# A change to a kernel

A Trainium2 kernel in Tile for eight cores. Each change is traced through the code before it is run; then its result is given, and at the end why.

## The inputs

From the reference program:

~~~python
kernel_name = 'mk_seq_preln_d1_jaxref_r4_77cb8c'
_drawn_inputs = setup_float32
def setup_float32(seed: int=0):
    np.random.seed(seed)
    _w = jnp.asarray
    def _L0_attn_setup():
        import jax, jax.numpy as jnp
        import numpy as np
        BLOCK = 64
        EPS = 1e-06
        def _silu(x):
            return x * jax.nn.sigmoid(x)
        key = jax.random.key(0)
        k1, k2, k3, k4 = jax.random.split(key, 4)
        embed_dim, hidden_dim = (512, 512)
        b, n, h = (2, 1024, 16)
        x = jax.random.normal(k1, (b, n, embed_dim), dtype=jnp.float32)
        slope_rate = jax.random.uniform(k2, (h, 1, 1), dtype=jnp.float32, minval=0.01, maxval=1.0)
        W_qkvu = jax.random.normal(k3, (4 * hidden_dim, embed_dim), dtype=jnp.float32) / np.sqrt(embed_dim)
        W_out = jax.random.normal(k4, (embed_dim, hidden_dim), dtype=jnp.float32) / np.sqrt(hidden_dim)
        return {'x': x, 'slope_rate': slope_rate, 'W_qkvu': W_qkvu, 'W_out': W_out}
    _L0_attn_in = _L0_attn_setup()
    def _L0_ffn_setup():
        import jax, jax.numpy as jnp
        import numpy as np
        HIDDEN = 512
        INTER = 1408
        B, S = (2, 512)
        def _ternary(key, shape):
            return jax.random.randint(key, shape, -1, 2).astype(jnp.float32)
        key = jax.random.key(0)
        ks = jax.random.split(key, 7)
        x = jax.random.normal(ks[0], (B, S, HIDDEN), dtype=jnp.float32)
        gate_w = _ternary(ks[1], (INTER, HIDDEN))
        up_w = _ternary(ks[2], (INTER, HIDDEN))
        down_w = _ternary(ks[3], (HIDDEN, INTER))
        gate_s = jax.random.uniform(ks[4], (INTER,), minval=0.01, maxval=0.1, dtype=jnp.float32)
        up_s = jax.random.uniform(ks[5], (INTER,), minval=0.01, maxval=0.1, dtype=jnp.float32)
        down_s = jax.random.uniform(ks[6], (HIDDEN,), minval=0.01, maxval=0.1, dtype=jnp.float32)
        return {'x': x, 'gate_w': gate_w, 'up_w': up_w, 'down_w': down_w, 'gate_s': gate_s, 'up_s': up_s, 'down_s': down_s}
    _L0_ffn_in = _L0_ffn_setup()
    _d = {'L0_attn_x': _L0_attn_in['x'], 'L0_attn_slope_rate': _L0_attn_in['slope_rate'], 'L0_attn_W_qkvu': _L0_attn_in['W_qkvu'], 'L0_attn_W_out': _L0_attn_in['W_out'], 'L0_ffn_gate_w': _L0_ffn_in['gate_w'], 'L0_ffn_up_w': _L0_ffn_in['up_w'], 'L0_ffn_down_w': _L0_ffn_in['down_w'], 'L0_ffn_gate_s': _L0_ffn_in['gate_s'], 'L0_ffn_up_s': _L0_ffn_in['up_s'], 'L0_ffn_down_s': _L0_ffn_in['down_s']}
    _x0 = _d['L0_attn_x']
    _d['L0_attn_x'] = jax.random.normal(jax.random.fold_in(jax.random.key(0), 1), (4, 1024, 512), dtype=_x0.dtype)
    del _x0
    return _d
def setup_float32(seed=0):
    import zlib
    import numpy as np
    out = dict(_drawn_inputs(seed))
    spreads = {}
    factors = {}
    for name, (base, spread) in spreads.items():
        noise = np.random.default_rng([zlib.crc32(name.encode()), seed]).standard_normal(out[name].shape)
        drawn = base * np.exp(spread * noise) if base else spread * noise
        out[name] = jnp.asarray(drawn.astype(out[name].dtype))
    for name, factor in factors.items():
        out[name] = (out[name] * factor).astype(out[name].dtype)
    return out
def setup_inputs():
    return {k: jnp.asarray(v).astype(jnp.bfloat16) for k, v in setup_float32(0).items()}
~~~

## The kernel

This version passes the check below.

~~~python
from contextlib import ExitStack
from concourse import bass, mybir
from concourse.libnrt import PhysicalAddress, logical_to_physical_core_id
from concourse.replica_groups import get_dma_mask_from_physical
BF = mybir.dt.bfloat16
F32 = mybir.dt.float32
ALU = mybir.AluOpType
ACT = mybir.ActivationFunctionType
POOL = mybir.EngineType.Pool
SP = mybir.EngineType.SP
ALL8 = ("core_a", "core_b", "hbm")
ARMS = 256
ENGINES = {mybir.EngineType.PE, mybir.EngineType.Activation, mybir.EngineType.DVE, POOL, SP}
def input_shard_spec():
    return {
        "L0_attn_x": (("core_a", "core_b"), "hbm", None),
        "L0_attn_W_out": (ALL8, None),
        "L0_ffn_gate_w": (None, ("core_b", "hbm")),
        "L0_ffn_up_w": (None, ("core_b", "hbm")),
        "L0_ffn_down_w": (ALL8, None),
        "L0_ffn_down_s": (ALL8,),
    }
def peer_of(arm, rank):
    logical = arm.logical - arm.logical % 8 + rank
    phys = logical_to_physical_core_id(logical, arm.node_id_4)
    return PhysicalAddress.from_phys(phys, arm.node_id_4)
def kernel(tc, ins, outs):
    nc = tc.nc
    out = outs[0]
    x_in = ins["L0_attn_x"]
    slope = ins["L0_attn_slope_rate"]
    wqkvu = ins["L0_attn_W_qkvu"]
    wout = ins["L0_attn_W_out"]
    gw, uw, dw = ins["L0_ffn_gate_w"], ins["L0_ffn_up_w"], ins["L0_ffn_down_w"]
    gs, us, ds_ = ins["L0_ffn_gate_s"], ins["L0_ffn_up_s"], ins["L0_ffn_down_s"]
    with ExitStack() as es:
        cp = es.enter_context(tc.sbuf_pool(name="const", bufs=1))
        wp = es.enter_context(tc.sbuf_pool(name="work", bufs=4))
        pp = es.enter_context(tc.psum_pool(name="pp", bufs=3))
        sp = es.enter_context(tc.psum_pool(name="sp", bufs=4))
        st = es.enter_context(tc.psum_pool(name="st", bufs=1))
        def ct(shape, dt, name, tag=None):
            return cp.tile(shape, dt, name=name, tag=tag or name)
        def ps(dt=F32, pool=pp):
            nm = {id(pp): "ps", id(sp): "sc"}[id(pool)]
            return pool.tile([128, 512 if dt == F32 else 1024], dt, name=nm, tag=nm)
        ev1 = ct([128, 8, 512], BF, "ev1")
        ev2 = ct([128, 8, 1664], BF, "ev2")
        ev3 = ct([128, 8, 704], BF, "ev3")
        mine1 = ct([128, 512], BF, "mine1")
        mine2 = ct([128, 1664], BF, "mine2")
        mine3 = ct([128, 704], BF, "mine3")
        sin = ct([128, 128], BF, "sin")
        pieces = [(0, 0, 512), (1, 0, 512), (2, 0, 512), (3, 0, 256), (3, 256, 256)]
        gath = [ct([128, 8, n], BF, f"gath{i}") for i, (_, _, n) in enumerate(pieces)]
        nc.gpsimd.memset(sin[:], 0.0)
        cc = es.enter_context(
            tc.collective(
                replica_groups=[list(range(8))],
                shared_outs=[ev1[:], ev2[:], ev3[:], sin[:]] + [g[:] for g in gath],
                sems=4 + len(pieces),
            )
        )
        s_w1, s_w2, s_w3, s_st, *s_g = cc.sems
        es.enter_context(tc.manual_schedule(engines=ENGINES))
        groups = "R p f -> S p R f"
        wz = ct([128, 512], BF, "wz")
        nc.vector.memset(wz[:], 0.0)
        pw = ps(pool=pp)
        def warm_pe(n):
            for _ in range(n):
                nc.tensor.matmul(pw[:], lhsT=wz[:, 0:128], rhs=wz[:], start=True, stop=True)
        warm_pe(9)
        nhalf = ct([128, 1], F32, "nhalf")
        nc.vector.memset(nhalf[:], -0.5)
        ones = ct([128, 1], BF, "ones")
        nc.vector.memset(ones[:], 1.0)
        warm = ct([128, 1], F32, "warm")
        nc.scalar.activation(warm[:], nhalf[:], ACT.Exp)
        xs = ct([128, 4, 512], BF, "xs")
        xv = x_in[0].rearrange("(t p) f -> p t f", p=128)
        wk_n = ct([128, 4, 512], BF, "wk_n")
        wq_n = ct([128, 4, 512], BF, "wq_n")
        qview = wqkvu[0:512, :].rearrange("(m p) f -> p m f", p=128)
        kview = wqkvu[512:1024, :].rearrange("(m p) f -> p m f", p=128)
        slh = ct([16, 1], BF, "slh")
        slb = ct([128, 16], BF, "slb")
        fd = ct([16, 256], BF, "fd")
        mask = ct([128, 16, 128], BF, "mask")
        dtab = ct([128, 4, 130], BF, "dtab")
        nc.sync.dma_start(slh[:], slope[:, :, 0])
        nc.sync.dma_start(xs[:, 0, :], xv[:, 0, :])
        nc.sync.dma_start(
            slb[:], slope[:, :, :].rearrange("h a b -> (h a b)").partition_broadcast(128)
        )
        nc.sync.dma_start(xs[:, 1, :], xv[:, 1, :])
        nc.sync.dma_start(wk_n[:, 0:2, :], kview[:, 0:2, :])
        nc.sync.dma_start(xs[:, 2:4, :], xv[:, 2:4, :])
        nc.sync.dma_start(wk_n[:, 2:4, :], kview[:, 2:4, :])
        dist = ct([16, 129], F32, "dist")
        nc.gpsimd.iota(dist[:], pattern=[[-1, 129]], base=128, channel_multiplier=0,
                       allow_small_or_imprecise_dtypes=True)
        nc.gpsimd.memset(fd[:, 129:256], 0.0)
        nslh = ct([16, 1], F32, "nslh")
        nc.vector.tensor_scalar_mul(nslh[:], slh[:], -1.0)
        nc.scalar.activation(fd[:, 0:129], dist[:], ACT.Exp, scale=nslh[:])
        fdd = tc.dram_tile([16, 256], BF, name="fdd")
        vu = ct([128, 512], BF, "vu")
        gu_n = ct([128, 11, 128], BF, "gu_n")
        wo_n = ct([64, 512], BF, "wo_n")
        dw_n = ct([64, 1408], BF, "dw_n")
        gus = ct([22, 128], BF, "gus")
        dsc = ct([64, 1], BF, "dsc")
        def load_mask(g0, g1):
            src = fdd[:]
            nc.sync.dma_start(
                mask[:, 4 * g0 : 4 * g1, :],
                bass.AP(src.tensor, src.offset + 4 * g0 * 256 + 1,
                        [[1, 128], [256, 4 * (g1 - g0)], [1, 128]]))
        for arm in tc.SwitchCoreId([SP], n=ARMS):
            r = arm.logical % 8
            nc.sync.dma_start(vu[:], wqkvu[1024 + r * 128 : 1152 + r * 128, :])
        nc.sync.dma_start(fdd[:], fd[:])
        nc.sync.dma_start(wq_n[:], qview)
        load_mask(0, 1)
        src = fdd[:]
        for j in range(4):
            nc.sync.dma_start(
                dtab[32 * j : 32 * j + 32, :, :],
                bass.AP(src.tensor, src.offset + j * 256, [[0, 32], [1024, 4], [1, 130]]))
        for arm in tc.SwitchCoreId([SP], n=ARMS):
            r = arm.logical % 8
            nc.sync.dma_start(gu_n[:], (gw if r < 4 else uw)[:, :].rearrange("(j p) f -> p j f", p=128))
        load_mask(1, 2)
        nc.sync.dma_start(wo_n[:], wout[:, :])
        load_mask(2, 4)
        nc.sync.dma_start(dsc[:], ds_[:].unsqueeze(1))
        nc.sync.dma_start(dw_n[:], dw[:, :])
        nc.sync.dma_start(gus[0:11, :], gs[:].rearrange("(j p) -> j p", p=128))
        nc.sync.dma_start(gus[11:22, :], us[:].rearrange("(j p) -> j p", p=128))
        ident = ct([128, 128], BF, "ident")
        nc.gpsimd.memset(ident[:], 0.0)
        nc.gpsimd.affine_select(
            out=ident[:], in_=ident[:], compare_op=ALU.not_equal, fill=1.0,
            base=0, pattern=[[-1, 128]], channel_multiplier=1,
        )
        lamh = ct([128, 16], F32, "lamh")
        lam = ct([128, 4, 4], F32, "lam")
        nc.scalar.activation(lamh[:], slb[:], ACT.Exp, scale=-128.0)
        def chunk_decay():
            nc.gpsimd.memset(lam[:, 0, :], 1.0)
            for j in range(4):
                sl_ = slice(32 * j, 32 * j + 32)
                nc.gpsimd.tensor_copy(
                    lam[sl_, 1, :], lamh[:].rearrange("p (g j) -> p j g", j=4)[sl_, j, :])
            for c in (2, 3):
                nc.gpsimd.tensor_tensor(lam[:, c, :], lam[:, c - 1, :], lam[:, 1, :], ALU.mult)
        warm2 = ct([128, 1], F32, "warm2")
        nc.scalar.activation(warm2[:], nhalf[:], ACT.Silu)
        def evac(eng, dst, src):
            if eng == "v":
                nc.vector.tensor_copy(dst, src)
            else:
                nc.scalar.copy(dst, src)
        def transpose4(src, dst, eng, pool=None):
            p = ps(BF, pool or pp)
            for k in range(4):
                nc.tensor.transpose(
                    p[:, k * 128 : k * 128 + 128], src[:, k * 128 : k * 128 + 128], ident[:]
                )
            evac(eng, dst, p[:, 0:512].rearrange("p (k f) -> p k f", k=4))
        def ln_stats(src):
            bn = wp.tile([128, 1, 6], F32, name="bn", tag="bn")
            nc.vector.bn_stats(bn[:, 0, :], src)
            return ln_final(bn)
        def ln_final(bn):
            mv = wp.tile([128, 2], F32, name="mv", tag="mv")
            rs = wp.tile([128, 1], F32, name="rs", tag="rs")
            nc.vector.bn_aggr(mv[:], bn[:])
            nc.gpsimd.tensor_scalar_add(rs[:], mv[:, 1:2], 1e-5)
            nc.gpsimd.tensor_tensor(rs[:], rs[:], nhalf[:], ALU.pow)
            return mv, rs
        def ln_apply(src, mv, rs):
            xn = wp.tile([128, 512], BF, name="xn", tag="xn")
            nc.vector.tensor_scalar(xn[:], src, mv[:, 0:1], rs[:], ALU.subtract, ALU.mult)
            return xn
        xTh = [ct([128, 4, 256], BF, f"xT{h}") for h in range(2)]
        def xT(k, t0, t1):
            return xTh[t0 // 2][:, k, (t0 % 2) * 128 : (t0 % 2 + t1 - t0) * 128]
        def xT_dst(t):
            return xTh[t // 2][:, :, (t % 2) * 128 : (t % 2 + 1) * 128]
        wkT = ct([128, 4, 512], BF, "wkT")
        wqT = ct([128, 4, 512], BF, "wqT")
        msl = [slice(m * 128, m * 128 + 128) for m in range(4)]
        s1 = [None] * 4
        s1[0] = ln_stats(xs[:, 0, :])
        s1[1] = ln_stats(xs[:, 1, :])
        xn0 = ln_apply(xs[:, 0, :], *s1[0])
        s1[2] = ln_stats(xs[:, 2, :])
        xn1 = ln_apply(xs[:, 1, :], *s1[1])
        s1[3] = ln_stats(xs[:, 3, :])
        xn2 = ln_apply(xs[:, 2, :], *s1[2])
        transpose4(wk_n[:, 0, :], wkT[:, :, msl[0]], "s", sp)
        warm_pe(2)
        transpose4(xn0, xT_dst(0), "s")
        transpose4(wk_n[:, 1, :], wkT[:, :, msl[1]], "s", sp)
        m1 = mine1[:].rearrange("p (k f) -> p k f", k=4)
        transpose4(vu, m1, "s")
        inc1 = cc.remote_dma_broadcast_einops(ev1[:], mine1[:], remote_sem=s_w1, repeat=groups)
        cc.wait_inc(s_w1, inc1, acquire=[ev1[:]])
        warm_pe(2)
        transpose4(xn1, xT_dst(1), "v")
        warm_pe(3)
        transpose4(wq_n[:, 0, :], wqT[:, :, msl[0]], "s", sp)
        xn3 = ln_apply(xs[:, 3, :], *s1[3])
        transpose4(xn2, xT_dst(2), "v")
        transpose4(wk_n[:, 2, :], wkT[:, :, msl[2]], "s", sp)
        transpose4(wk_n[:, 3, :], wkT[:, :, msl[3]], "s", sp)
        kT = ct([128, 4, 512], BF, "kT")
        qT = ct([128, 4, 512], BF, "qT")
        qd = ct([128, 4, 512], BF, "qd")
        uT = [ct([128, 4, 256], BF, f"uT{h}") for h in range(2)]
        vN = ct([128, 4, 512], BF, "vN")
        kd = ct([128, 4, 512], BF, "kd")
        def proj_mm(p, w, g, t0, t1):
            for k in range(4):
                nc.tensor.matmul(p[:, t0 * 128 : t1 * 128], lhsT=w[:, k, msl[g]],
                                 rhs=xT(k, t0, t1), start=k == 0, stop=k == 3)
        def proj(w, dst, g):
            p = ps()
            proj_mm(p, w, g, 0, 2)
            proj_mm(p, w, g, 2, 4)
            nc.scalar.activation(dst[:, g, :], p[:], ACT.Silu)
        def qdecay(g, eng=nc.gpsimd):
            eng.tensor_tensor(
                qd[:, g, :].rearrange("p (c m) -> p c m", c=4),
                qT[:, g, :].rearrange("p (c m) -> p c m", c=4),
                dtab[:, g, 127::-1].unsqueeze(1).to_broadcast([128, 4, 128]), ALU.mult)
        gusT = ct([128, 22], F32, "gusT")
        dsf = ct([64, 1], F32, "dsf")
        dd = ct([64, 64], BF, "dd")
        def share2():
            p = ps()
            for k in range(4):
                nc.tensor.matmul(p[:, k * 64 : k * 64 + 64], lhsT=wo_n[:, msl[k]],
                                 rhs=ident[0:64, 0:64], start=True, stop=True)
            nc.scalar.copy(mine2[:, 1408:1664], p[:, 0:256])
            for j0, j1 in ((0, 6), (6, 11)):
                p = ps(BF)
                for j in range(j0, j1):
                    nc.tensor.transpose(p[:, (j - j0) * 128 : (j - j0) * 128 + 128],
                                        gu_n[:, j, :], ident[:])
                nc.scalar.copy(mine2[:, j0 * 128 : j1 * 128], p[:, 0 : (j1 - j0) * 128])
            inc2 = cc.remote_dma_broadcast_einops(ev2[:], mine2[:], remote_sem=s_w2, repeat=groups)
            cc.wait_inc(s_w2, inc2, acquire=[ev2[:]])
        def ffn_scales():
            p = ps(BF)
            nc.tensor.transpose(p[:, 0:22], gus[:], ident[0:22, 0:22])
            nc.scalar.copy(gusT[:], p[:, 0:22])
        def share3():
            for j0, j1 in ((0, 8), (8, 11)):
                p = ps()
                for j in range(j0, j1):
                    nc.tensor.matmul(p[:, (j - j0) * 64 : (j - j0) * 64 + 64],
                                     lhsT=dw_n[:, j * 128 : j * 128 + 128],
                                     rhs=dd[:], start=True, stop=True)
                nc.scalar.copy(mine3[:, j0 * 64 : j1 * 64], p[:, 0 : (j1 - j0) * 64])
        def send3():
            inc3 = cc.remote_dma_broadcast_einops(ev3[:], mine3[:], remote_sem=s_w3, repeat=groups)
            cc.wait_inc(s_w3, inc3, acquire=[ev3[:]])
        P = [None] * 16
        def scores(g):
            banks = [ps(pool=sp) for _ in range(4)]
            for c in range(4):
                for j in range(4):
                    sl_ = slice(32 * j, 32 * j + 32)
                    nc.tensor.matmul(banks[j][:, msl[c]], lhsT=kT[sl_, g, msl[c]],
                                     rhs=qT[sl_, g, msl[c]], start=True, stop=True)
            for j in range(4):
                pt = cp.tile([128, 4, 128], BF, name="P", tag=f"P{4 * g + j}")
                src = banks[j][:].rearrange("p (c m) -> p c m", c=4)
                if j == 3:
                    raw = wp.tile([128, 4, 128], BF, name="raw", tag="raw", bufs=4)
                    nc.scalar.copy(raw[:], src)
                    src = raw[:]
                nc.vector.tensor_tensor(
                    pt[:], src, mask[:, 4 * g + j, ::-1].unsqueeze(1).to_broadcast([128, 4, 128]),
                    ALU.mult)
                P[4 * g + j] = pt
        def vproj(t):
            p = ps()
            for k in range(4):
                nc.tensor.matmul(p[:], lhsT=xT(k, t, t + 1), rhs=ev1[:, 0:4, msl[k]],
                                 start=k == 0, stop=k == 3)
            nc.scalar.copy(vN[:, t, :], p[:])
        kdT = ct([128, 4, 512], BF, "kdT")
        def kdecay(g):
            nc.gpsimd.tensor_tensor(
                kdT[:, g, :].rearrange("p (c m) -> p c m", c=4),
                kT[:, g, :].rearrange("p (c m) -> p c m", c=4),
                dtab[:, g, 1:129].unsqueeze(1).to_broadcast([128, 4, 128]), ALU.mult)
        def ktrans(t):
            p = ps(BF)
            for g in range(4):
                nc.tensor.transpose(p[:, msl[g]], kdT[:, g, msl[t]], ident[:])
            nc.scalar.copy(kd[:, t, :], p[:, 0:512])
        pk0, pq0, pk1 = ps(), ps(), ps()
        proj_mm(pk0, wkT, 0, 0, 2)
        transpose4(xn3, xT_dst(3), "v", sp)
        proj_mm(pq0, wqT, 0, 0, 2)
        proj_mm(pk1, wkT, 1, 0, 2)
        proj_mm(pk0, wkT, 0, 2, 4)
        nc.scalar.activation(kT[:, 0, :], pk0[:], ACT.Silu)
        proj_mm(pq0, wqT, 0, 2, 4)
        nc.scalar.activation(qT[:, 0, :], pq0[:], ACT.Silu)
        proj_mm(pk1, wkT, 1, 2, 4)
        nc.scalar.activation(kT[:, 1, :], pk1[:], ACT.Silu)
        del pk0, pq0, pk1
        def wtrans(w_n, w_t, m):
            transpose4(w_n[:, m, :], w_t[:, :, msl[m]], "v", pp)
        L = ct([128, 4, 128], F32, "L")
        fs = ct([128, 128], BF, "fs")
        tmp = ct([128, 128], F32, "tmp")
        def b3(a):
            return a.rearrange("p (g e) -> p g e", g=4)
        pa = st.tile([128, 4, 128], F32, name="st", tag="st")
        def states(c):
            for g in range(4):
                for j in range(4):
                    h = 4 * g + j
                    nc.tensor.matmul(
                        pa[32 * j : 32 * j + 32, c, g * 32 : g * 32 + 32],
                        lhsT=kd[:, c, h * 32 : h * 32 + 32], rhs=vN[:, c, h * 32 : h * 32 + 32],
                        start=True, stop=True)
        lam1 = lam[:, 1, :].unsqueeze(2).to_broadcast([128, 4, 32])
        def chain_mul(c):
            nc.vector.tensor_tensor(b3(tmp[:]), b3(L[:, c, :]), lam1, ALU.mult)
        def chain(c):
            if c == 0:
                nc.vector.tensor_copy(L[:, 1, :], pa[:, 0, :])
            else:
                dst = L[:, c + 1, :] if c < 3 else fs[:]
                nc.vector.tensor_tensor(dst, tmp[:], pa[:, c, :], ALU.add)
            if c < 3:
                chain_mul(c + 1)
        def uproj(half, g):
            p = ps()
            for k in range(4):
                nc.tensor.matmul(p[:, 0:256], lhsT=ev1[:, 4 + g, msl[k]], rhs=xTh[half][:, k, :],
                                 start=k == 0, stop=k == 3)
            nc.scalar.mul(uT[half][:, g, :], p[:, 0:256], 512.0 ** 0.5)
        wtrans(wq_n, wqT, 1)
        kdecay(0)
        kdecay(1)
        scores(0)
        proj(wkT, kT, 2)
        kdecay(2)
        proj(wkT, kT, 3)
        kdecay(3)
        proj(wqT, qT, 1)
        share2()
        nc.gpsimd.memset(L[:, 0, :], 0.0)
        chunk_decay()
        wtrans(wq_n, wqT, 2)
        wtrans(wq_n, wqT, 3)
        scores(1)
        proj(wqT, qT, 2)
        qdecay(0)
        qdecay(1)
        vproj(0)
        ktrans(0)
        ktrans(1)
        scores(2)
        qdecay(2)
        vproj(1)
        states(0)
        chain(0)
        ktrans(2)
        ktrans(3)
        vproj(2)
        states(1)
        chain(1)
        nc.gpsimd.tensor_copy(dsf[:], dsc[:])
        nc.gpsimd.tensor_scalar_mul(dd[:], ident[0:64, 0:64], dsf[:, 0:1])
        vproj(3)
        states(2)
        chain(2)
        uproj(0, 0)
        states(3)
        chain(3)
        for arm in tc.SwitchCoreId([POOL], n=ARMS):
            r = arm.logical % 8
            if r % 2 == 0:
                to = peer_of(arm, r + 1)
                cc.remote_dma(sin[:], fs[:], remote_sem=s_st, pid=to.pnc, routing_id=to.rid,
                              dma_engine_mask=get_dma_mask_from_physical(arm.pa.phys, to.phys))
            else:
                cc.wait_inc(s_st, 16, acquire=[sin[:]])
        proj(wqT, qT, 3)
        uproj(0, 1)
        scores(3)
        qdecay(3, nc.vector)
        uproj(0, 2)
        uproj(0, 3)
        ffn_scales()
        share3()
        send3()
        S = ct([128, 4, 128], F32, "S")
        Sb = ct([128, 4, 128], BF, "Sb")
        for c in (0, 2):
            nc.vector.tensor_tensor(
                S[:, c : c + 2, :].rearrange("p c (g e) -> p c g e", g=4),
                b3(sin[:]).unsqueeze(1).to_broadcast([128, 2, 4, 32]),
                lam[:, c : c + 2, :].unsqueeze(3).to_broadcast([128, 2, 4, 32]), ALU.mult)
            nc.vector.tensor_tensor(Sb[:, c : c + 2, :], S[:, c : c + 2, :], L[:, c : c + 2, :], ALU.add)
        def part(t, c0, n):
            return t[:].rearrange("p a b -> p (a b)")[:, c0 * 512 : c0 * 512 + n * 4].rearrange(
                "p (a b) -> p a b", a=4)
        uo = [part(wk_n, c, 128) for c in range(4)]
        osq = [part(wq_n, c, 128) for c in range(4)]
        x1 = ct([128, 4, 512], F32, "x1")
        x2T = [part(wkT, t, 128) for t in range(4)]
        p0a, p0b = ps(pool=sp), st.tile([128, 512], F32, name="st", tag="st")
        po = [None] + [ps(pool=sp) for _ in range(3)]
        def po_at(c, g):
            if c:
                return po[c][:, msl[g]]
            return (p0a if g < 2 else p0b)[:, msl[g % 2]]
        def av(c):
            for g in range(4):
                for j in range(4):
                    h = 4 * g + j
                    nc.tensor.matmul(po_at(c, g)[32 * j : 32 * j + 32],
                                     lhsT=vN[:, c, h * 32 : h * 32 + 32], rhs=P[h][:, c, :],
                                     start=g == 0 or (c == 0 and g == 2), stop=False)
        def inter(c):
            for g in range(4):
                for j in range(4):
                    sl_ = slice(32 * j, 32 * j + 32)
                    nc.tensor.matmul(po_at(c, g)[sl_],
                                     lhsT=Sb[sl_, c, g * 32 : g * 32 + 32], rhs=qd[sl_, g, msl[c]],
                                     start=False, stop=g == 3 or (c == 0 and g == 1),
                                     tile_position=(32 * j, 32 * j))
        def halves(c):
            if c:
                return [(slice(0, 4), po[c][:].rearrange("p (g m) -> p g m", g=4))]
            return [(slice(0, 2), p0a[:, 0:256].rearrange("p (g m) -> p g m", g=2)),
                    (slice(2, 4), p0b[:, 0:256].rearrange("p (g m) -> p g m", g=2))]
        def square(c, h=0):
            gs_, pv = halves(c)[h]
            nc.scalar.activation(osq[c][:, gs_, :], pv, ACT.Square)
        def gated(c, h=0):
            gs_, pv = halves(c)[h]
            nc.vector.tensor_tensor(uo[c][:, gs_, :], pv, uT[c // 2][:, gs_, msl[c % 2]], ALU.mult)
        rmss = [None] * 4
        def rms(t):
            pr = st.tile([128, 512], F32, name="st", tag="st")
            for g in range(4):
                nc.tensor.matmul(pr[:, 0:1], lhsT=osq[t][:, g, :], rhs=ones[:],
                                 start=g == 0, stop=g == 3)
            r = wp.tile([128, 1], F32, name="rms", tag="rms")
            nc.vector.tensor_scalar_add(r[:], pr[:, 0:1], 512e-6)
            nc.gpsimd.tensor_tensor(r[:], r[:], nhalf[:], ALU.pow)
            rmss[t] = r
        lnd = [None] * 4
        def outproj(t, c0=0, n=512, pool=None):
            p = ps(pool=pool or pp)
            for g in range(4):
                a = 1408 + g * 64
                nc.tensor.matmul(p[:, 0:n], lhsT=uo[t][:, g, :],
                                 rhs=ev2[:, c0 // 64 : (c0 + n) // 64, a : a + 64],
                                 start=g == 0, stop=g == 3)
            return p
        def resid(t, p, c0=0, n=512):
            nc.vector.scalar_tensor_tensor(x1[:, t, c0 : c0 + n], p[:, 0:n], rmss[t][:],
                                           xs[:, t, c0 : c0 + n], ALU.mult, ALU.add)
        def stats2(t):
            lnd[t] = ln_stats(x1[:, t, :])
        def ln2(t):
            lnd[t] = ln_apply(x1[:, t, :], *lnd[t])
        def trans2(t):
            transpose4(lnd[t], x2T[t], "s")
        av(0)
        av(1)
        inter(0)
        gated(0, 0)
        square(0, 1)
        gated(0, 1)
        square(0, 0)
        inter(1)
        uproj(1, 0)
        rms(0)
        q0a = outproj(0, 0, 256)
        q0b = outproj(0, 256, 256)
        gated(1)
        square(1)
        st0 = wp.tile([128, 2, 6], F32, name="st0", tag="st0")
        resid(0, q0a, 0, 256)
        nc.vector.bn_stats(st0[:, 0, :], x1[:, 0, 0:256])
        resid(0, q0b, 256, 256)
        nc.vector.bn_stats(st0[:, 1, :], x1[:, 0, 256:512])
        lnd[0] = ln_final(st0)
        del q0a, q0b
        uproj(1, 1)
        uproj(1, 2)
        uproj(1, 3)
        rms(1)
        p1 = outproj(1)
        av(2)
        inter(2)
        square(2)
        ln2(0)
        trans2(0)
        resid(1, p1)
        del p1
        av(3)
        inter(3)
        square(3)
        stats2(1)
        gated(2)
        gated(3)
        hd = [ct([128, 11, 128], BF, f"hd{t}") for t in range(4)]
        def gate_up(t, j):
            p = ps(pool=sp)
            for w in range(2):
                for k in range(4):
                    nc.tensor.matmul(p[:, msl[w]],
                                     lhsT=ev2[:, 4 * w + k, j * 128 : j * 128 + 128],
                                     rhs=x2T[t][:, k, :], start=k == 0, stop=k == 3)
            sg = wp.tile([128, 128], BF, name="sg", tag="sg")
            nc.scalar.activation(sg[:], p[:, 0:128], ACT.Silu, scale=gusT[:, j : j + 1])
            nc.vector.scalar_tensor_tensor(hd[t][:, j, :], p[:, 128:256], gusT[:, 11 + j : 12 + j],
                                           sg[:], ALU.mult, ALU.mult)
        ov = out[:, :, :].rearrange("b (h t p) f -> p t (b h) f", h=2, t=4)
        def down(i):
            t, c0, n = pieces[i]
            p = ps()
            for j in range(11):
                nc.tensor.matmul(p[:, 0:n], lhsT=hd[t][:, j, :],
                                 rhs=ev3[:, c0 // 64 : (c0 + n) // 64, j * 64 : j * 64 + 64],
                                 start=j == 0, stop=j == 10)
            y = wp.tile([128, n], BF, name="y", tag=f"y{i}", bufs=1)
            nc.vector.tensor_tensor(y[:], p[:, 0:n], x1[:, t, c0 : c0 + n], ALU.add)
            for arm in tc.SwitchCoreId([POOL, SP], n=ARMS):
                r = arm.logical % 8
                to = peer_of(arm, 0)
                if r != 0:
                    cc.remote_dma(gath[i][:, r, :], y[:], remote_sem=s_g[i], pid=to.pnc,
                                  routing_id=to.rid,
                                  dma_engine_mask=get_dma_mask_from_physical(arm.pa.phys, to.phys))
                else:
                    n_in = 0
                    for q in range(1, 8):
                        n_in += bin(get_dma_mask_from_physical(
                            peer_of(arm, q).phys, arm.pa.phys)).count("1")
                    cc.wait_inc(s_g[i], n_in, acquire=[gath[i][:]])
                    nc.sync.dma_start(ov[:, t, 0, c0 : c0 + n], y[:])
                    nc.sync.dma_start(ov[:, t, 1:8, c0 : c0 + n], gath[i][:, 1:8, :])
        pend = {}
        for t in range(4):
            for j in range(11):
                gate_up(t, j)
                if t == 0:
                    if j == 1:
                        ln2(1)
                    elif j == 3:
                        trans2(1)
                elif t < 3:
                    n = t + 1
                    if j == 0:
                        rms(n)
                        pend[n] = outproj(n)
                    elif j == 1:
                        resid(n, pend.pop(n))
                    elif j == 2:
                        stats2(n)
                    elif j == 4:
                        ln2(n)
            if 0 < t < 3:
                trans2(t + 1)
            down(t)
        down(4)
~~~

## The check

Each version is built for the chip and then run in the instruction-level simulator with its race detector on. The run must end, and the outputs must be finite and agree with the reference within bounds. A version can fail by a data race, a semaphore race, a deadlock, NaN or inf, wrong values, a read of memory that it has not written, or a refusal by the build. The simulator fills memory that was never written with NaN and refuses most reads of bytes that still belong to an earlier tile. Tile gives a tile its slot at its first write; tiles of one tag take their slots in the order in which the code first writes them, while other ready work may be reordered; a deadlock over slots is found when the kernel is built.

## Change 1, to the kernel above

~~~diff
--- before.py
+++ after.py
@@ -36,14 +36,14 @@
     with ExitStack() as es:
         cp = es.enter_context(tc.sbuf_pool(name="const", bufs=1))
         wp = es.enter_context(tc.sbuf_pool(name="work", bufs=4))
-        pp = es.enter_context(tc.psum_pool(name="pp", bufs=3))
-        sp = es.enter_context(tc.psum_pool(name="sp", bufs=4))
-        st = es.enter_context(tc.psum_pool(name="st", bufs=1))
+        pool = es.enter_context(tc.psum_pool(name="ps", bufs=1))
+        pp, sp, st = [0, 1, 2], [3, 4, 5, 6], [7]
         def ct(shape, dt, name, tag=None):
             return cp.tile(shape, dt, name=name, tag=tag or name)
-        def ps(dt=F32, pool=pp):
-            nm = {id(pp): "ps", id(sp): "sc"}[id(pool)]
-            return pool.tile([128, 512 if dt == F32 else 1024], dt, name=nm, tag=nm)
+        def ps(dt=F32, ring=pp):
+            b = ring.pop(0)
+            ring.append(b)
+            return pool.tile([128, 512 if dt == F32 else 1024], dt, name="ps", tag=f"b{b}")
         ev1 = ct([128, 8, 512], BF, "ev1")
         ev2 = ct([128, 8, 1664], BF, "ev2")
         ev3 = ct([128, 8, 704], BF, "ev3")
@@ -66,7 +66,7 @@
         groups = "R p f -> S p R f"
         wz = ct([128, 512], BF, "wz")
         nc.vector.memset(wz[:], 0.0)
-        pw = ps(pool=pp)
+        pw = ps(ring=st)
         def warm_pe(n):
             for _ in range(n):
                 nc.tensor.matmul(pw[:], lhsT=wz[:, 0:128], rhs=wz[:], start=True, stop=True)
@@ -270,7 +270,7 @@
             cc.wait_inc(s_w3, inc3, acquire=[ev3[:]])
         P = [None] * 16
         def scores(g):
-            banks = [ps(pool=sp) for _ in range(4)]
+            banks = [ps(ring=sp) for _ in range(4)]
             for c in range(4):
                 for j in range(4):
                     sl_ = slice(32 * j, 32 * j + 32)
@@ -323,13 +323,13 @@
         tmp = ct([128, 128], F32, "tmp")
         def b3(a):
             return a.rearrange("p (g e) -> p g e", g=4)
-        pa = st.tile([128, 4, 128], F32, name="st", tag="st")
+        pa = ps(ring=st)
         def states(c):
             for g in range(4):
                 for j in range(4):
                     h = 4 * g + j
                     nc.tensor.matmul(
-                        pa[32 * j : 32 * j + 32, c, g * 32 : g * 32 + 32],
+                        pa[32 * j : 32 * j + 32, c * 128 + g * 32 : c * 128 + g * 32 + 32],
                         lhsT=kd[:, c, h * 32 : h * 32 + 32], rhs=vN[:, c, h * 32 : h * 32 + 32],
                         start=True, stop=True)
         lam1 = lam[:, 1, :].unsqueeze(2).to_broadcast([128, 4, 32])
@@ -337,10 +337,10 @@
             nc.vector.tensor_tensor(b3(tmp[:]), b3(L[:, c, :]), lam1, ALU.mult)
         def chain(c):
             if c == 0:
-                nc.vector.tensor_copy(L[:, 1, :], pa[:, 0, :])
+                nc.vector.tensor_copy(L[:, 1, :], pa[:, msl[0]])
             else:
                 dst = L[:, c + 1, :] if c < 3 else fs[:]
-                nc.vector.tensor_tensor(dst, tmp[:], pa[:, c, :], ALU.add)
+                nc.vector.tensor_tensor(dst, tmp[:], pa[:, msl[c]], ALU.add)
             if c < 3:
                 chain_mul(c + 1)
         def uproj(half, g):
@@ -420,8 +420,8 @@
         osq = [part(wq_n, c, 128) for c in range(4)]
         x1 = ct([128, 4, 512], F32, "x1")
         x2T = [part(wkT, t, 128) for t in range(4)]
-        p0a, p0b = ps(pool=sp), st.tile([128, 512], F32, name="st", tag="st")
-        po = [None] + [ps(pool=sp) for _ in range(3)]
+        p0a, p0b = ps(ring=sp), ps(ring=st)
+        po = [None] + [ps(ring=sp) for _ in range(3)]
         def po_at(c, g):
             if c:
                 return po[c][:, msl[g]]
@@ -454,7 +454,7 @@
             nc.vector.tensor_tensor(uo[c][:, gs_, :], pv, uT[c // 2][:, gs_, msl[c % 2]], ALU.mult)
         rmss = [None] * 4
         def rms(t):
-            pr = st.tile([128, 512], F32, name="st", tag="st")
+            pr = ps(ring=st)
             for g in range(4):
                 nc.tensor.matmul(pr[:, 0:1], lhsT=osq[t][:, g, :], rhs=ones[:],
                                  start=g == 0, stop=g == 3)
@@ -464,7 +464,7 @@
             rmss[t] = r
         lnd = [None] * 4
         def outproj(t, c0=0, n=512, pool=None):
-            p = ps(pool=pool or pp)
+            p = ps(ring=pool or pp)
             for g in range(4):
                 a = 1408 + g * 64
                 nc.tensor.matmul(p[:, 0:n], lhsT=uo[t][:, g, :],
@@ -521,7 +521,7 @@
         gated(3)
         hd = [ct([128, 11, 128], BF, f"hd{t}") for t in range(4)]
         def gate_up(t, j):
-            p = ps(pool=sp)
+            p = ps(ring=sp)
             for w in range(2):
                 for k in range(4):
                     nc.tensor.matmul(p[:, msl[w]],
~~~

### Trace

1. Hunks in diff order.
 - Pools: three PSUM pools (3, 4 and 1 buffers) become one pool `ps`, `bufs=1`, with tags `b0`..`b7`. `pp`, `sp` and `st` become lists of bank numbers.
 - `ps`: the second parameter becomes `ring`. It pops the head, appends it again, and makes a tile with tag `b{b}`.
 - `pw` moves from the 3-slot group to `st`, tag b7.
 - `scores`: four tiles from ring `sp`.
 - `pa`: shape [128,4,128] becomes [128,512], tag b7. `states` indexes columns flat.
 - `chain`: two reads become `pa[:, msl[..]]`.
 - `p0a`, `p0b`, `po`: rings `sp`, `st`, `sp`.
 - `rms`: `pr` from `st`. `outproj`: `ring=pool or pp`. `gate_up`: ring `sp`.

2. Names first. Does any call still pass `pool=` to `ps`, or a pool object where a list is expected? Calls in the printed code are `ps()`, `ps(BF)`, `ps(BF, pool or pp)` in `transpose4`, and the edited `ring=` calls. `transpose4` passes its second argument by position, so it lands in `ring`. Its local `pool` is a list or None, and a non-empty list is truthy. After `pop(0)` and `append` the list `st = [7]` again has one element. Inside `ps`, the name `pool` is the kernel's variable, which is assigned once; the parameters named `pool` in `transpose4` and `outproj` do not reach it. The default `ring=pp` binds the same list object, so the rotation is shared. `msl` is assigned before `pa` and before any call of `chain`. Nothing rebinds `st`, since `st0` is another name.

3. Space. Each tile is 512 × 4 B or 1024 × 2 B, so 2048 B, one bank. Eight tags with one buffer each make 16 KiB per partition, which is exactly the 8 banks that the Trainium skill gives PSUM ("PSUM — Partial Sum Buffer"). No other PSUM tile is created in the printed lines.

4. Shapes of `pa`. `states`: for c=0, g=0 columns 0:32; for c=2, g=1 columns 288:320; for c=3, g=3 columns 480:512. The old form `[c, g*32]` with 128 per c gives the same offsets. `chain(0)` copies `pa[:, 0:128]` into `L[:, 1, :]`, [128,128] on both sides. `chain(3)` adds `tmp` [128,128] and `pa[:, 384:512]` into `fs` [128,128]. One PSUM input per VectorE instruction remains. Each column block has been written by all four j, covering 128 partitions, before its chain call.

5. The bank is now fixed at the `tile()` call, with one buffer. Question: does a tile's first write come, in code order, before the last use of the previous tile of that bank? That would make a wait on a later instruction. Ring `st` (b7): `pw` is written by `warm_pe(9)`, `(2)`, `(2)`, `(3)`, the last just before the `wq_n` block 0 transpose. `pa` is created later and first written by `states(0)`; no `warm_pe` follows. `pa` is last read by `chain(3)`. `p0b` is first written by `av(0)`, after it, and last read by `gated(0, 1)`. `rms(0)` then writes `pr`, read by `tensor_scalar_add`; `rms(1)`, `rms(2)` and `rms(3)` follow in turn. Each handover runs forward.

6. Ring `sp` (3,4,5,6), by hand. Transposes: wk0→3, wk1→4, wq0→5, wk2→6, wk3→3, xn3→4. The next head is 5, so `scores(0)` takes banks 5,6,3,4. It takes four each time, so `scores(1)`, `(2)` and `(3)` take the same. `p0a`→5, `po[1]`→6, `po[2]`→3, `po[3]`→4. All `scores(3)` banks are read inside `scores(3)`, by VectorE or by the `raw` copy, before `av(0)`. `po[2]` and `po[3]` are created early but no `sp` call lies between their creation and `av(3)`. `gate_up(0,0)`→5, after both readers of `p0a`; `gate_up(0,1)`→6; `(0,2)`→3 and `(0,3)`→4, after `square(2)`, `gated(2)`, `square(3)` and `gated(3)`. Later `gate_up` tiles are consumed in their own call.

7. Ring `pp` (0,1,2), first part. xn0→0, vu→1, xn1→2, xn2→0, then `pk0`→1, `pq0`→2, `pk1`→0. The three open together use three different banks, and their previous tiles were evacuated by `evac` in the same `transpose4`. The xn3 transpose between them is in `sp`. wtrans 1→1, after the activation that reads `pk0`. Then proj k2→2, k3→0, q1→1; `share2`→2,0,1; wtrans 2→2, 3→0; proj q2→1; vproj0→2; ktrans0→0; ktrans1→1; vproj1→2; ktrans2→0; ktrans3→1; vproj2→2; vproj3→0; uproj(0,0)→1. Each is read within its own function.

8. Ring `pp`, the tiles that outlive their function. proj q3→2, uproj(0,1)→0, (0,2)→1, (0,3)→2, `ffn_scales`→0, `share3`→1,2. uproj(1,0)→0, `q0a`→1, `q0b`→2. uproj(1,1)→0; uproj(1,2)→1 comes after `resid(0, q0a, ...)`; uproj(1,3)→2 comes after `resid(0, q0b, ...)`. `p1`→0, trans2(0)→1, then `resid(1, p1)` with no call on bank 0 before it. trans2(1)→2, down(0)→0. t=1: `pend[2]`→1, resid at j=1, trans2(2)→2, down(1)→0. t=2: `pend[3]`→1, trans2(3)→2, down(2)→0. t=3: down(3)→1, down(4)→2. No bank is asked for while an unread tile holds it.

9. Are tiles freed while Python still holds them? `pw`, `pa`, `p0b` and `po` sit in closures. In the earlier code `pa`, `p0b` and `pr` shared one `st` buffer while `states` and `po_at` still held the first two, and that version ends. Release therefore follows accesses or the next tile, not the life of the Python name. A `pw` kept in `warm_pe` does not block `pa`.

10. PSUM collisions and accumulate bits. Bank b7 has VectorE reading `pa` in `chain(c)` while `states(c+1)` writes the same bank from TensorE. The tile is one tensor, so Tile serialises the two engines per bank. `pw` to `pa` is TensorE after TensorE: the Trainium skill says that matmuls start and complete in program order ("TensorE: Matmul & The Clock Gate"), and both use K=128, one row tile. The four row tiles of `scores` still go to four separate banks. The start flags of `av` and `inter` are untouched, each `po` tile still has its own bank, and `p0a` and `p0b` are in 5 and 7.

11. Semaphores, DMAs and SBUF tiles are not touched by any hunk. No wait lost its increment.

12. Weighing. The riskiest new access is the first write of `states(0)` into b7, the bank that `pw` now occupies; it closes at the last `warm_pe(3)`, far earlier in the code. The next is uproj(1,2) in the bank of `q0a`, closed by `resid(0, q0a, 0, 256)`. All slot handovers run forward in code order, so no cycle is expected and values should be unchanged. The forecast is a pass.

Verdict before the run: it passes the check (chance of passing: 93 in 100).

### Result

The version passed the check.

## Why change 1 passed

A near version deadlocked:

~~~text
concourse.bass_interp.DeadlockException: Deadlock detected!
Tile ps_775 (needed by I-776, InstMatmult from kernel.py::168) is waiting for a slot of tag 'b0' of pool 'ps' (bufs=1); all of that tag's slots are held by ps_123.
If the tiles on a line above must be live at the same time, raise bufs= for their tag or give some of them another tag.
Core 0, ins I-777, InstMatmult from kernel.py::168 deadlocked waiting for instruction I-776, InstMatmult from kernel.py::168 to start in instruction I-777
Core 0, ins I-778, InstMatmult from kernel.py::168 deadlocked waiting for instruction I-777, InstMatmult from kernel.py::168 to start in instruction I-778
[cut]
~~~

From that version to this one:

~~~diff
--- before.py
+++ after.py
@@ -67,5 +67,5 @@
         wz = ct([128, 512], BF, "wz")
         nc.vector.memset(wz[:], 0.0)
-        pw = ps()
+        pw = ps(ring=st)
         def warm_pe(n):
             for _ in range(n):
~~~

The easiest place to break is `pw`, the tile that outlives its neighbours. `ps` now fixes a bank when it is called (`b = ring.pop(0)`), and each tag has one buffer. `warm_pe` is called four times and writes `pw` in each call, the last as `warm_pe(3)` after `transpose4(xn1, xT_dst(1), "v")`.

`pw = ps(ring=st)` puts it in b7. The next b7 tile, `pa`, is first written by `states(0)`, after that last call.

In the near version `pw = ps()` takes b0. Then xn0 gets b1, `vu` b2, and xn1 comes round to b0. Its transposes need b0 while `warm_pe(3)`, later in code, still has to write `pw`. The schedule is manual, so neither can go first.

The message fits: `ps_775` waits for tag `b0`, held by `ps_123`, and the waiting instructions are InstMatmult from one line. Line 168 of the kernel is the `nc.tensor.transpose` of `transpose4`, and the first `transpose4` tile on b0 is xn1's, made while `pw` holds b0; so `ps_775` is xn1's transpose tile and `ps_123` is `pw`.

The older kernel was protected by `bufs=3` on one tag: `pw` kept one slot and the other two served the transposes.

The rule, from the code and the message: with one buffer per tag and a manual schedule, a tile's last use on an engine must precede, in code, that engine's first write of the next tile of that tag.

The trace in hindsight. The forecast was right. Step 5 decided it: it put the last `warm_pe(3)` before `states(0)` and found each b7 handover running forward. Steps 6 to 8 recount correctly: for example xn1 in bank 2, `p0a` in 5, `q0a` in 1, `down(4)` in 2. 

Step 9 inferred from the older `st` buffer that a held Python name does not keep a slot; the pass agrees with that. The result also settles the doubt about cycles over slots, since the build finds those. The trace did not set b7 against the `pp` ring for `pw`, which is what the near version shows. What the chip does is not run.

To carry over. When a shared pool of several buffers becomes fixed one-buffer banks in rotation, find each tile that is written or read again after later tiles have been made, and check that no later tile of its bank is first written before its last use.
